# A change to a kernel

A Trainium2 kernel in raw Bass. Each change is traced through the code before it is run; then its result is given, and at the end why.

## The inputs

From the reference program:

~~~python
kernel_name = 'mk_gnn_preln_d2_gnn_r32_c69fe7'
~~~

The reference program's inputs, by name, type and shape:

~~~text
x: float32 [3125, 64]
src: int32 [103125]
dst: int32 [103125]
edge_weight: float32 [103125]
L0_gnn_W: float32 [64, 128]
L0_gnn_bn_gamma: float32 [64]
L0_gnn_bn_beta: float32 [64]
L0_gnn_bn_mean: float32 [64]
L0_gnn_bn_var: float32 [64]
L1_gnn_manifold_weights: float32 [11]
~~~

## The kernel

This version passes the check below. Parts that the changes do not touch are left out, as marked.

~~~python
from contextlib import ExitStack
import concourse.bass as bass
from concourse import mybir
F32 = mybir.dt.float32
F16 = mybir.dt.float16
I32 = mybir.dt.int32
I16 = mybir.dt.int16
ALU = mybir.AluOpType
ACT = mybir.ActivationFunctionType
AX = mybir.AxisListType
N = 3125
C = 64
P = 125
NJ = N // P
E = 103125
T = E // P
G = 11
SLOTS = 3
NG = T // G
BODY = NG // SLOTS
OH = 3
WIDE = 4
BUNDLES = [tuple(range(k, min(k + WIDE, G))) for k in range(0, G, WIDE)]
NB = len(BUNDLES)
PIECES = [(0, 6), (6, G)]
WINDOW = P
TROWS = T // G
Q_UP = 256.0
CHUNK = 500
BPC = CHUNK // P
CHUNKS = [(c * CHUNK, min(CHUNK, N - c * CHUNK)) for c in range(-(-N // CHUNK))]
NC = len(CHUNKS)
LAYERS = 10
UJ = 5
NQ = NJ // UJ
RESIDENT = (1, 4)
STREAMED = (NC - 1) * (NQ - len(RESIDENT))
RING = 3
LN_EPS = 1e-5
BN_EPS = 1e-5
NORM_EPS = 1e-8
W_UP = 512.0
RSQRT_MAGIC = float(0x5F3759DF)
A_HI = 2.0 ** -11
H_UP = 4096.0
UNSCALE = 1.0 / (W_UP * A_HI * H_UP)
def gnn_kernel(nc, x_d, src_d, dst_d, ew_d, w_d, gamma_d, beta_d, mean_d, var_d, mix_d, out_d):
    p_d = nc.dram_tensor("p_rows", (N, C), F32, kind="Internal").ap()
    q_d = nc.dram_tensor("q_rows", (N + 1, C), F32, kind="Internal").ap()
    q16_d = nc.dram_tensor("q_halves", (N, 2 * C), F16, kind="Internal").ap()
    key_d = nc.dram_tensor("key_rows", (T, P), F32, kind="Internal").ap()
    adj_d = nc.dram_tensor("adjacency", (N * N + WIDE * P, 1), F32, kind="Internal").ap()
    adj_rows = adj_d[0:N * N, :].rearrange("(j p d) o -> p j (d o)", p=P, d=N)
    split_d = nc.dram_tensor("split_units", (STREAMED, P, UJ * 2 * CHUNK), F16, kind="Internal").ap()
    ctx = ExitStack()
    with ctx:
        def sb(name, shape, dt):
            return ctx.enter_context(nc.sbuf_tensor(name, shape, dt))
        def sem(name):
            return ctx.enter_context(nc.semaphore(name))
        ps = [ctx.enter_context(nc.psum_tensor(f"bank{b}", [128, 512], F32)) for b in range(8)]
        z_acc = sb("z_acc", [P, NJ, C], F32)
        mix = sb("mix", [P, LAYERS + 1], F32)
        fold = sb("fold", [128, C], F32)
        hh_all = sb("hh_all", [P, 4, NJ, 2 * C], F16)
        hh = [[hh_all[:, 2 * a + s] for s in range(2)] for a in range(2)]
        stage0 = sb("stage0", [P, UJ * CHUNK], F32)
        UNIT = UJ * 2 * CHUNK
        LAST = NJ * 2 * P
        n_res = (NC - 1) * len(RESIDENT)
        ARENA = (n_res + RING) * UNIT + LAST
        arena = sb("arena", [P, ARENA], F16)
        res = [arena[:, k * UNIT:(k + 1) * UNIT].rearrange("p (j h d) -> p j h d", j=UJ, h=2) for k in range(n_res)]
        last_adj = arena[:, n_res * UNIT:n_res * UNIT + LAST].rearrange("p (j h d) -> p j h d", j=NJ, h=2)
        ring = [arena[:, n_res * UNIT + LAST + k * UNIT:n_res * UNIT + LAST + (k + 1) * UNIT]
                .rearrange("p (j h d) -> p j h d", j=UJ, h=2) for k in range(RING)]
        stage = [stage0[:, :]] + [arena[:, a0:a0 + UNIT].bitcast(F32)
                                  for a0 in (ARENA - UNIT, n_res * UNIT, (n_res - 1) * UNIT)]
        at = [0]
        def carve(shape, dt):
            n = 1
            for s in shape:
                n *= s
            halves = n if dt in (F16, I16) else 2 * n
            at[0] += at[0] % 2
            v = arena[:, at[0]:at[0] + halves]
            at[0] += halves
            assert at[0] <= ARENA
            v = v if dt == F16 else v.bitcast(dt)
            if len(shape) == 2:
                v = v.rearrange("p (a b) -> p a b", b=shape[1])
            return v
        src_f = carve([T], F32)
        dst_f = carve([T], F32)
        w_up = carve([T], F32)
        key_f = carve([T], F32)
        to_spare = carve([T], F32)
        in_window = carve([T], F32)
        cols = carve([T], F32)
        q_index = carve([T], I32)
        w16 = carve([T, 2], F16)
        window_node = carve([NG], F32)
        first_node = carve([NG], F32)
        first_i = carve([NG], I32)
        outside = carve([1], I32)
        inside = carve([1], F32)
        iota16 = carve([N + 1], I16)
        onehot = [carve([N + 1], F16) for _ in range(OH)]
        ident = carve([P], F32)
        ones = carve([P], F32)
        before = carve([WIDE, P], F16)
        iota_sq = carve([P], I32)
        spare_i = carve([1], I32)
        spare_f = carve([1], F32)
        row_f = carve([1], F32)
        rows_at = at[0]
        keyrow = [carve([G, P], F32) for _ in range(SLOTS)]
        dstrow = [carve([G, P], I32) for _ in range(SLOTS)]
        rows = [arena[:, rows_at + k * 2 * G * P:rows_at + (k + 1) * 2 * G * P].bitcast(F32)
                .rearrange("p (a b) -> p a b", b=P) for k in range(6)]
        src_row_i, dst_row_i, w_row, src_row, dst_row, key_row = rows
        src_row_i, dst_row_i = src_row_i.bitcast(I32), dst_row_i.bitcast(I32)
        pick_dst = [carve([G, P], F16) for _ in range(SLOTS)]
        REP = sum(len(b) * (len(b) + 1) // 2 * P for b in BUNDLES)
        repeat = carve([REP], F16)
        count = [carve([G], F32) for _ in range(SLOTS)]
        shift = carve([G], F32)
        src_x = [carve([G], I32) for _ in range(SLOTS)]
        q_x = carve([G], I32)
        adj_x = [carve([G], I32) for _ in range(SLOTS)]
        src_c = [carve([G], F32) for _ in range(SLOTS)]
        key_c = carve([G], F32)
        node_c = carve([1], F32)
        w16_c = [carve([G, 2], F16) for _ in range(SLOTS)]
        later = [carve([2 * G], F32) for _ in range(SLOTS)]
        w_sum = [carve([G], F32) for _ in range(SLOTS)]
        q_window = [carve([2 * C], F16) for _ in range(SLOTS)]
        gathers_at = at[0]
        p_g = [carve([G, C], F32) for _ in range(SLOTS)]
        msg = [carve([G, C], F32) for _ in range(SLOTS)]
        norm_s, norm_c = (hh_all[:, k].rearrange("p j c -> p (j c)").bitcast(F32).rearrange("p (j c) -> p j c", c=C)
                          for k in (2, 3))
        h0t = arena[:, gathers_at:gathers_at + 2 * N].bitcast(F32)
        assert at[0] >= gathers_at + 2 * N
        msg16 = [carve([G, 2 * C], F16) for _ in range(SLOTS)]
        zeros = carve([N], F32)
        zeros16 = carve([128 + CHUNK], F16)
        pq = hh_all[:, 0:2].rearrange("p a j c -> p (a j c)").bitcast(F32).rearrange("p (j c) -> p j c", c=2 * C)
        q16 = hh_all[:, 2]
        w_nat = carve([2 * C], F32)
        w_t = carve([2 * C], F32)
        w_fold = carve([2 * C], F32)
        bn = carve([4, C], F32)
        inv = carve([C], F32)
        bias = carve([C], F32)
        halves_sb = [sb(f"halves_sb{k}", [128, CHUNK], F32) for k in range(2)]
        stat = [sb(f"stat{k}", [P, NJ], F32) for k in range(4)]
        square = sb("square", [P, BPC * C], F32)
        h_new = sb("h_new", [P, BPC * C], F32)
        n_sq = [sb(f"n_sq{k}", [P, BPC], F32) for k in range(2)]
        n_eps = [sb(f"n_eps{k}", [P, BPC], F32) for k in range(2)]
        n_tanh = [sb(f"n_tanh{k}", [P, BPC], F32) for k in range(2)]
        factor = [sb(f"factor{k}", [P, BPC], F32) for k in range(2)]
        iota_fold = halves_sb[1][:, 0:C].bitcast(I32)
        fold_b = halves_sb[0][:, 0:C]
        edges_loaded, x_loaded, bn_loaded, mix_loaded, w_loaded = (
            sem(n) for n in ("edges_loaded", "x_loaded", "bn_loaded", "mix_loaded", "w_loaded"))
        iotas_ready, ident_ready, zeros_ready = sem("iotas_ready"), sem("ident_ready"), sem("zeros_ready")
        zero_filled = sem("zero_filled")
        key_ready, rows_turned, columns_copied, columns_ready, key_stored = (
            sem(n) for n in ("key_ready", "rows_turned", "columns_copied", "columns_ready", "key_stored"))
        firsts_ready, firsts_spread, inside_ready, inside_summed, windows_ready = (
            sem(n) for n in ("firsts_ready", "firsts_spread", "inside_ready", "inside_summed", "windows_ready"))
        window_made, window_out = sem("window_made"), sem("window_out")
        q_ready, q_step, q_landed = sem("q_ready"), sem("q_step"), sem("q_landed")
        h0_ready, h0_turned, h0t_copied = sem("h0_ready"), sem("h0_turned"), sem("h0t_copied")
        w_turned, w_folded, pq_made, pq_ready, pq_stored = (
            sem("w_turned"), sem("w_folded"), sem("pq_made"), sem("pq_ready"), sem("pq_stored"))
        dve_step = sem("dve_step")
        keyrow_loaded = [sem(f"keyrow_loaded{s}") for s in range(SLOTS)]
        gathered = [sem(f"gathered{s}") for s in range(SLOTS)]
        keyrow_free, bundles_begun, groups_begun, repeat_ready, repeat_out, prep_ready = (
            sem("keyrow_free"), sem("bundles_begun"), sem("groups_begun"), sem("repeat_ready"), sem("repeat_out"), sem("prep_ready"))
        scattered = sem("scattered")
        pre_ready, msg_hi_ready, msg_ready = sem("pre_ready"), sem("msg_hi_ready"), sem("msg_ready")
        msg_done = sem("msg_done")
        pq_copied = sem("pq_copied")
        onehot_ready, onehot_free = sem("onehot_ready"), sem("onehot_free")
        out0_ready, out0_copied, out0_turned, out0_added = (
            sem("out0_ready"), sem("out0_copied"), sem("out0_turned"), sem("out0_added"))
        h1_ready = sem("h1_ready")
        adj_loaded = [sem(f"adj_loaded{k}") for k in range(len(stage))]
        adj_hi_ready, adj_split, stage_free = sem("adj_hi_ready"), sem("adj_split"), sem("stage_free")
        unit_stored = [sem(f"unit_stored{k}") for k in range(2)]
        streamed = [sem(f"streamed{k}") for k in range(RING)]
        unit_used = sem("unit_used")
        product_ready, bank_free, turned, squared, eps_ready, tanh_ready, new_ready, hi_ready, hh_ready = (
            sem(n) for n in ("product_ready", "bank_free", "turned", "squared", "eps_ready", "tanh_ready",
                             "new_ready", "hi_ready", "hh_ready"))
        out_stored = sem("out_stored")
        block = ctx.enter_context(nc.Block())
        units = [(c, q) for c in range(NC - 1) for q in range(NQ)]
        streamed_of = {}
        resident_of = {}
        for c, q in units:
            if q in RESIDENT:
                resident_of[c, q] = len(resident_of)
            else:
                streamed_of[c, q] = len(streamed_of)
        SPLITS = [(c, q, UJ * q, UJ) for c, q in units] + [(NC - 1, 0, 0, 20), (NC - 1, 1, 20, 5)]
        STAGE = [k % len(stage) if k < len(SPLITS) - 4 else k % 2 for k in range(len(SPLITS))]
        def split_out(c, q):
            if c == NC - 1:
                return last_adj[:, 20 * q:20 + 5 * q]
            return res[resident_of[c, q]] if (c, q) in resident_of else ring[streamed_of[c, q] % 2]
        @block.sync
        def _(sp):
# ... lines 218 to 221 left out
            sp.dma_start(w_nat[0:C, :], w_d).then_inc(w_loaded, 16)
            for k, dram in enumerate((gamma_d, beta_d, mean_d, var_d)):
                sp.dma_start(bn[:, k, :], dram.partition_broadcast(P)).then_inc(bn_loaded, 16)
            sp.dma_start(mix[:], mix_d.partition_broadcast(P)).then_inc(mix_loaded, 16)
# ... lines 226 to 230 left out
            sp.wait_ge(zeros_ready, 1)
            sp.dma_start(q_d[N:N + 1, :], zeros[0:1, 0:C]).then_inc(pq_stored, 16)
            sp.dma_start(q16_d.rearrange("(j p) c -> p j c", p=P), q16).then_inc(pq_stored, 16)
            sp.wait_ge(pq_stored, 64)
# ... lines 235 to 237 left out
            key_flat = key_d.rearrange("t p -> (t p)")
            with sp.Fori(0, BODY) as i:
                for s in range(SLOTS):
                    g = i * SLOTS + s
                    node = sp.value_load(first_i[0:1, bass.ds(g, 1)], min_val=0, max_val=N - WINDOW)
                    sp.wait_ge(keyrow_free, g + 1)
                    for p0, p1 in PARTS:
                        sp.dma_start(keyrow[s][p0:p1].rearrange("p a b -> p (a b)"),
                                     key_flat[bass.ds(g * (G * P), G * P)].partition_broadcast(p1 - p0)
                                     ).then_inc(keyrow_loaded[s], 16)
                        sp.dma_start(dstrow[s][p0:p1].rearrange("p a b -> p (a b)"),
                                     dst_d[bass.ds(g * (G * P), G * P)].partition_broadcast(p1 - p0)
                                     ).then_inc(keyrow_loaded[s], 16)
                    sp.wait_ge(window_out, g * 2 + 2)
                    sp.dma_start(q_window[s][0:WINDOW, :], q16_d[bass.ds(node, WINDOW), :]).then_inc(keyrow_loaded[s], 16)
            sp.wait_ge(scattered, 16 * T + 16)
            for k, (c, q, j0, nj) in enumerate(SPLITS):
                d0, nd = CHUNKS[c]
                if k == 1:
                    sp.wait_ge(out0_ready, 1)
                if STAGE[k] in STAGE[:k]:
                    sp.wait_ge(stage_free, max(m for m in range(k) if STAGE[m] == STAGE[k]) + 1)
                for p0, p1 in PARTS:
                    sp.dma_start(stage[STAGE[k]][p0:p1, 0:nj * nd].rearrange("p (j d) -> p j d", d=nd),
                                 adj_rows[p0:p1, j0:j0 + nj, d0:d0 + nd]).then_inc(adj_loaded[STAGE[k]], 16)
            sp.wait_ge(unit_stored[0], 32 * (STREAMED - STREAMED // 2))
            sp.wait_ge(unit_stored[1], 32 * (STREAMED // 2))
            sp.wait_ge(stage_free, len(SPLITS))
            sp.wait_ge(unit_used, RING + STREAMED)
            def stream(i, r0):
                for v in range(STREAMED):
                    sp.wait_ge(unit_used, i * (2 * STREAMED) + (r0 * STREAMED + v + 1))
                    for p0, p1 in PARTS:
                        sp.dma_start(ring[v % RING][p0:p1].rearrange("p j h d -> p (j h d)"),
                                     split_d[v, p0:p1]).then_inc(streamed[v % RING], 16)
            stream(0, 1)
            with sp.Fori(0, LAYERS // 2 - 1) as i:
                stream(i, 2)
                stream(i, 3)
            sp.wait_ge(hh_ready, NC * (LAYERS + 1))
            sp.dma_start(out_d.rearrange("(j p) c -> p j c", p=P), z_acc[:]).then_inc(out_stored, 16)
            sp.wait_ge(out_stored, 16)
        @block.gpsimd
        def _(pool):
            nc.gpsimd.iota(iota16, pattern=[[1, N + 1]], base=0, channel_multiplier=0).then_inc(iotas_ready, 1)
            nc.gpsimd.iota(iota_sq, pattern=[[1, P]], base=0, channel_multiplier=-1).then_inc(iotas_ready, 1)
            nc.gpsimd.iota(spare_i, pattern=[[1, 1]], base=N * N, channel_multiplier=1).then_inc(iotas_ready, 1)
            nc.gpsimd.iota(iota_fold, pattern=[[1, C]], base=0, channel_multiplier=-1).then_inc(iotas_ready, 1)
            pool.sem_inc(bundles_begun, 2 * NB)
            pool.wait_ge(zeros_ready, 1)
            nc.gpsimd.dma_start(adj_d[N * N:N * N + WIDE * P, :].rearrange("(p a) o -> p (a o)", a=WIDE), zeros[:, 0:WIDE]
                                ).then_inc(scattered, 16)
            pool.wait_ge(pq_stored, 64)
            pool.wait_ge(windows_ready, 1)
            some_outside = pool.value_load(outside[0:1, 0:1], min_val=0, max_val=E)
            def group(i, s):
                pool.wait_ge(prep_ready, i * SLOTS + (s + 1))
                pool.sem_inc(groups_begun, 1)
                for bundle in BUNDLES:
                    for k in bundle:
                        nc.gpsimd.indirect_dma_start(
                            out=p_g[s][:, k, :], out_offset=None, in_=p_d,
                            in_offset=bass.IndirectOffsetOnAxis(ap=src_x[s][:, k:k + 1], axis=0)
                        ).then_inc(gathered[s], 16)
                    if bundle == BUNDLES[0]:
                        pool.wait_ge(zero_filled, 32 * NJ)
                    pool.wait_ge(scattered, i * (SLOTS * G * 16) + (s * G + bundle[0]) * 16 + 16)
                    pool.sem_inc(bundles_begun, 1)
                    for k in bundle:
                        nc.gpsimd.indirect_dma_start(
                            out=adj_d, out_offset=bass.IndirectOffsetOnAxis(ap=adj_x[s][:, k:k + 1], axis=0),
                            in_=w_sum[s][:, k:k + 1], in_offset=None, compute_op=ALU.add).then_inc(scattered, 16)
                g = i * SLOTS + s
                with pool.If(some_outside > 0):
                    nc.gpsimd.tensor_copy(q_x, q_index[:, bass.ds(g * G, G)]).then_inc(q_step, 1)
                    pool.wait_ge(q_step, g + 1)
                    pool.wait_ge(gathered[s], i * (16 * G) + 16 * G)
                    pool.sem_inc(groups_begun, 1)
                    for k in range(G):
                        nc.gpsimd.indirect_dma_start(
                            out=p_g[s][:, k, :], out_offset=None, in_=q_d,
                            in_offset=bass.IndirectOffsetOnAxis(ap=q_x[:, k:k + 1], axis=0),
                            compute_op=ALU.add).then_inc(q_landed, 16)
                    pool.wait_ge(q_landed, g * (16 * G) + 16 * G)
                pool.sem_inc(q_ready, 1)
            with nc.gpsimd.Fori(0, BODY) as i:
                for s in range(SLOTS):
                    group(i, s)
        @block.scalar
        def _(act):
            act.sem_inc(window_out, 2 * SLOTS)
            act.wait_ge(zeros_ready, 1)
            for j in range(NJ):
                if j == NJ // 2:
                    act.wait_ge(keyrow_loaded[1], 80)
                for p0, p1 in PARTS:
                    nc.scalar.dma_start(adj_rows[p0:p1, j, :], zeros[p0:p1]).then_inc(zero_filled, 16)
            def window_rows(g, s, piece):
                k0, k1 = PIECES[piece]
                act.wait_ge(window_made, g * 2 + (piece + 1))
                if piece == 0:
                    nc.scalar.activation(later[s], ps[7][0:P, REP_AT:REP_AT + 2 * G], ACT.Copy).then_inc(repeat_out, 1)
                nc.scalar.activation(msg[s][:, k0:k1, :],
                                     ps[7][0:P, 0:(k1 - k0) * C].rearrange("p (k c) -> p k c", c=C),
                                     ACT.Copy, scale=1.0 / Q_UP).then_inc(window_out, 1)
            def message(g, s):
                act.wait_ge(pre_ready, g + 1)
                nc.scalar.activation(msg[s], msg[s], ACT.Silu).then_inc(msg_done, 1)
                act.wait_ge(msg_done, g + 1)
                nc.scalar.activation(msg16[s][:, :, 0:C], msg[s], ACT.Copy).then_inc(msg_hi_ready, 1)
            for g in range(2):
                window_rows(g, g, 0)
                window_rows(g, g, 1)
            with nc.scalar.Fori(0, BODY - 1) as i:
                for s in range(SLOTS):
                    message(i * SLOTS + s, s)
                    window_rows(i * SLOTS + (s + 2), (s + 2) % SLOTS, 0)
                    window_rows(i * SLOTS + (s + 2), (s + 2) % SLOTS, 1)
            for s in range(SLOTS):
                g = (BODY - 1) * SLOTS + s
                message(g, s)
                if g + 2 < NG:
                    window_rows(g + 2, (s + 2) % SLOTS, 0)
                    window_rows(g + 2, (s + 2) % SLOTS, 1)
            act.wait_ge(out0_ready, 1)
            for c, (d0, nd) in enumerate(CHUNKS):
                if c >= 2:
                    act.wait_ge(out0_turned, c - 1)
                nc.scalar.activation(halves_sb[c % 2][:, 0:nd], ps[c][:, 0:nd], ACT.Copy).then_inc(out0_copied, 1)
            def high_half(k):
                c, q, j0, nj = SPLITS[k]
                nd = CHUNKS[c][1]
                act.wait_ge(adj_loaded[STAGE[k]], 32 * STAGE[:k + 1].count(STAGE[k]))
                if (c, q) in streamed_of and streamed_of[c, q] >= 2:
                    v = streamed_of[c, q]
                    act.wait_ge(unit_stored[v % 2], 32 * (v // 2))
                    act.wait_ge(unit_used, RING + v - 1)
                if k == len(SPLITS) - 3:
                    act.wait_ge(stage_free, k - 1)
                nc.scalar.activation(split_out(c, q)[:, :, 0, :],
                                     stage[STAGE[k]][:, 0:nj * nd].rearrange("p (j d) -> p j d", d=nd),
                                     ACT.Copy, scale=A_HI).then_inc(adj_hi_ready, 1)
            def store_unit(k):
                if SPLITS[k][:2] in streamed_of:
                    v = streamed_of[SPLITS[k][:2]]
                    act.wait_ge(adj_split, k + 1)
                    for p0, p1 in PARTS:
                        nc.scalar.dma_start(split_d[v, p0:p1],
                                            ring[v % 2][p0:p1].rearrange("p j h d -> p (j h d)")
                                            ).then_inc(unit_stored[v % 2], 16)
            high_half(0)
            high_half(1)
            act.wait_ge(h1_ready, 1)
            nc.scalar.activation(hh[0][0][:, :, 0:C], norm_c, ACT.Copy, scale=H_UP).then_inc(hi_ready, 1)
            act.wait_ge(hh_ready, NC)
            act.sem_inc(bank_free, NC)
            store_unit(0)
            def new_values(i, r0, c):
                d0, nd = CHUNKS[c]
                kk = r0 * NC + c
                k = i * (2 * NC) + kk
                b = kk % 2
                w = nd // P * C
                act.wait_ge(product_ready, k + 1)
                nc.scalar.activation(halves_sb[b][:, 0:nd], ps[ACC[c]][:, 0:nd], ACT.Copy,
                                     scale=UNSCALE).then_inc(bank_free, 1)
                act.wait_ge(turned, k + 1)
                nc.scalar.activation(square[:, 0:w], ps[TURN[c]][0:P, 0:w], ACT.Square).then_inc(squared, 1)
                act.wait_ge(eps_ready, k + 1)
                nc.scalar.activation(n_tanh[b][:, 0:nd // P], n_eps[b][:, 0:nd // P], ACT.Tanh).then_inc(tanh_ready, 1)
                act.wait_ge(new_ready, k + 1)
                nc.scalar.activation(hh[1 - r0 % 2][0][:, d0 // P:(d0 + nd) // P, 0:C],
                                     h_new[:, 0:w].rearrange("p (j c) -> p j c", c=C), ACT.Copy,
                                     scale=H_UP).then_inc(hi_ready, 1)
# ... lines 412 to 417 left out
            for c in range(NC):
                new_values(0, 1, c)
            with nc.scalar.Fori(0, LAYERS // 2 - 1) as i:
                for r0 in (2, 3):
                    for c in range(NC):
                        new_values(i, r0, c)
        @block.vector
        def _(dve):
            done = [0]
            def link(ins):
                done[0] += 1
                ins.then_inc(dve_step, 1)
                dve.wait_ge(dve_step, done[0])
            def rsqrt(did, y, t, v):
                yi = y.bitcast(I32)
                did(nc.vector.tensor_scalar(yi, v.bitcast(I32), 1, None, ALU.logical_shift_right))
                did(nc.vector.tensor_scalar(yi, yi, -1.0, RSQRT_MAGIC, ALU.mult, ALU.add))
                for _ in range(3):
                    did(nc.vector.scalar_tensor_tensor(out=t, in0=y, scalar=-0.5, in1=y, op0=ALU.mult, op1=ALU.mult))
                    did(nc.vector.tensor_tensor(t, t, v, ALU.mult))
                    did(nc.vector.scalar_tensor_tensor(out=y, in0=t, scalar=1.5, in1=y, op0=ALU.add, op1=ALU.mult))
            def layernorm_relu(x, out, sq):
                mean, var, neg, rstd = (s[:, :] for s in stat)
                wide = (lambda v: v.unsqueeze(2).to_broadcast([P, NJ, C]))
                link(nc.vector.tensor_reduce(out=mean, in_=x, axis=AX.X, op=ALU.add))
                link(nc.vector.tensor_scalar(neg, mean, -1.0 / C, None, ALU.mult))
                link(nc.vector.tensor_tensor(out, x, wide(neg), ALU.add))
                link(nc.vector.tensor_tensor(sq, out, out, ALU.mult))
                link(nc.vector.tensor_reduce(out=var, in_=sq, axis=AX.X, op=ALU.add))
                link(nc.vector.tensor_scalar(neg, var, 1.0 / C, LN_EPS, ALU.mult, ALU.add))
                rsqrt(link, rstd, mean, neg)
                link(nc.vector.tensor_tensor(sq, out, wide(rstd), ALU.mult))
                return nc.vector.tensor_scalar(out, sq, 0.0, None, ALU.max)
            dve.sem_inc(keyrow_free, SLOTS)
            dve.sem_inc(onehot_ready, 1)
            nc.vector.memset(zeros, 0.0).then_inc(zeros_ready, 1)
            nc.vector.memset(zeros16, 0.0).then_inc(zeros_ready, 1)
            dve.wait_ge(x_loaded, 16)
# ... lines 456 to 461 left out
            link(nc.vector.tensor_copy(spare_f, spare_i))
            nc.vector.tensor_scalar(row_f, spare_f, -float(N * N), None, ALU.add)
            nc.vector.tensor_scalar(fold_b, iota_fold, -float(C), None, ALU.is_equal)
            link(nc.vector.tensor_scalar(fold[:], iota_fold, 0.0, None, ALU.is_equal))
            link(nc.vector.tensor_tensor(fold[:], fold[:], fold_b, ALU.add))
# ... lines 467 to 470 left out
            link(nc.vector.scalar_tensor_tensor(
                out=key_row[0:TROWS].rearrange("q a p -> q (a p)"),
                in0=src_row[0:TROWS].rearrange("q a p -> q (a p)"), scalar=float(N),
                in1=dst_row[0:TROWS].rearrange("q a p -> q (a p)"), op0=ALU.mult, op1=ALU.add))
            dve.sem_inc(key_ready, 1)
            for n, column in enumerate((src_f, dst_f, w_up)):
                for half, (a0, a1) in enumerate(((0, 6), (6, G))):
                    dve.wait_ge(rows_turned, 2 * n + half + 1)
                    nc.vector.tensor_copy(column[:, a0 * TROWS:a1 * TROWS],
                                          ps[2 * (n % 2) + half][0:P, 0:(a1 - a0) * TROWS]
                                          ).then_inc(columns_copied, 1)
            dve.wait_ge(columns_copied, 6)
            link(nc.vector.scalar_tensor_tensor(out=key_f, in0=src_f, scalar=float(N), in1=dst_f,
                                                op0=ALU.mult, op1=ALU.add))
            dve.sem_inc(columns_ready, 1)
            link(nc.vector.tensor_scalar(w_up, w_up, W_UP, None, ALU.mult))
            link(nc.vector.tensor_copy(w16[:, :, 0], w_up))
            link(nc.vector.tensor_tensor(w16[:, :, 1], w_up, w16[:, :, 0], ALU.subtract))
            link(nc.vector.tensor_scalar(to_spare, key_f, -1.0, spare_f, ALU.mult, ALU.add))
            for n in range(1, WIDE):
                own = to_spare.rearrange("p (g k) -> p g k", k=G)[:, :, n:G:WIDE]
                last = nc.vector.tensor_scalar(own, own, float(n * P), None, ALU.add)
            link(last)
            dve.wait_ge(firsts_spread, 1)
            link(nc.vector.tensor_scalar(first_node, ps[4][0:P, 0:NG], float(N - WINDOW), None, ALU.min))
            nc.vector.tensor_copy(first_i, first_node)
            nc.vector.tensor_scalar(window_node, first_node, row_f, None, ALU.add)
            grouped = (lambda v: v.rearrange("p (g k) -> p g k", k=G))
            link(nc.vector.tensor_tensor(grouped(cols), grouped(dst_f),
                                         first_node.unsqueeze(2).to_broadcast([P, NG, G]), ALU.subtract))
            link(nc.vector.tensor_scalar(in_window, cols, 0.0, None, ALU.is_ge))
            link(nc.vector.scalar_tensor_tensor(out=in_window, in0=cols, scalar=float(WINDOW), in1=in_window,
                                                op0=ALU.is_lt, op1=ALU.mult))
            link(nc.vector.tensor_scalar(cols, dst_f, -1.0, float(N), ALU.mult, ALU.add))
            link(nc.vector.tensor_tensor(cols, cols, in_window, ALU.mult))
            link(nc.vector.tensor_tensor(q_index, cols, dst_f, ALU.add))
            link(nc.vector.tensor_reduce(out=inside, in_=in_window, axis=AX.X, op=ALU.add))
            dve.sem_inc(inside_ready, 1)
            dve.wait_ge(inside_summed, 1)
            link(nc.vector.tensor_scalar(outside, ps[5][0:P, 0:1], -1.0, float(E), ALU.mult, ALU.add))
            dve.sem_inc(windows_ready, 1)
            dve.wait_ge(bn_loaded, 64)
            link(nc.vector.tensor_scalar(bias, bn[:, 3, :], BN_EPS, None, ALU.add))
            rsqrt(link, inv, bn[:, 3, :], bias)
            link(nc.vector.tensor_tensor(inv, inv, bn[:, 0, :], ALU.mult))
            link(nc.vector.tensor_tensor(bias, inv, bn[:, 2, :], ALU.mult))
            link(nc.vector.tensor_tensor(bias, bn[:, 1, :], bias, ALU.subtract))
            dve.wait_ge(w_turned, 1)
            link(nc.vector.tensor_copy(w_t[0:C, :], ps[3][0:C, 0:2 * C]))
            link(nc.vector.tensor_tensor(w_t[0:C, 0:C], w_t[0:C, 0:C], w_t[0:C, C:2 * C], ALU.subtract))
            nc.vector.tensor_tensor(w_fold[0:C, 0:C], w_t[0:C, 0:C], inv[0:C], ALU.mult).then_inc(w_folded, 1)
            nc.vector.tensor_tensor(w_fold[0:C, C:2 * C], w_t[0:C, C:2 * C], inv[0:C], ALU.mult).then_inc(w_folded, 1)
            for c, (d0, nd) in enumerate(CHUNKS):
                dve.wait_ge(h0_turned, c + 1)
                nc.vector.tensor_copy(h0t[0:C, d0:d0 + nd], ps[4 + c % 2][0:C, 0:nd]).then_inc(h0t_copied, 1)
            for c, (d0, nd) in enumerate(CHUNKS):
                dve.wait_ge(pq_made, c + 1)
                nj = nd // P
                got = ps[6 + c % 2][0:P, 0:nj * 2 * C].rearrange("p (j c) -> p j c", c=2 * C)
                nc.vector.tensor_tensor(pq[:, d0 // P:d0 // P + nj, 0:C], got[:, :, 0:C],
                                        bias.unsqueeze(1).to_broadcast([P, nj, C]), ALU.add)
                link(nc.vector.tensor_copy(pq[:, d0 // P:d0 // P + nj, C:2 * C], got[:, :, C:2 * C]))
                dve.sem_inc(pq_copied, 1)
            link(nc.vector.tensor_scalar(q16[:, :, 0:C], pq[:, :, C:2 * C], Q_UP, None, ALU.mult))
            link(nc.vector.scalar_tensor_tensor(out=q16[:, :, C:2 * C], in0=pq[:, :, C:2 * C], scalar=Q_UP,
                                                in1=q16[:, :, 0:C], op0=ALU.mult, op1=ALU.subtract))
            dve.sem_inc(pq_ready, 1)
            base0 = done[0]
            def counted(step0, steps):
                step = [0]
                def did(ins):
                    step[0] += 1
                    assert step[0] <= steps
                    ins.then_inc(dve_step, 1)
                    dve.wait_ge(dve_step, step0 + step[0])
                return did
            def prep_columns(g, slot_turn, s, step0, used_before=True):
                did = counted(step0, 1)
                own = bass.ds(g * G, G)
                dve.wait_ge(bundles_begun, g * NB + 1)
                if used_before:
                    dve.wait_ge(onehot_ready, (g - 2) * G + 1)
                nc.vector.tensor_copy(w16_c[s], w16[:, own, :])
                nc.vector.tensor_copy(src_x[s], src_f[:, own])
                nc.vector.tensor_copy(src_c[s], src_f[:, own])
                nc.vector.tensor_copy(node_c, window_node[:, bass.ds(g, 1)])
                did(nc.vector.tensor_copy(key_c, key_f[:, own]))
                dve.wait_ge(keyrow_loaded[s], slot_turn * 80 + 80)
            def prep_repeats(s, tiles):
                at = 0
                for bundle in BUNDLES:
                    for n, k in enumerate(bundle):
                        w = (n + 1) * P
                        if k in tiles:
                            nc.vector.scalar_tensor_tensor(
                                out=repeat[:, at:at + w],
                                in0=keyrow[s][:, bundle[0]:k + 1, :].rearrange("p a b -> p (a b)"),
                                scalar=key_c[:, k:k + 1],
                                in1=before[:, WIDE - 1 - n:WIDE, :].rearrange("p a b -> p (a b)"),
                                op0=ALU.is_equal, op1=ALU.mult, accum_out=count[s][:, k:k + 1])
                        at += w
            def prep_window(s, step0):
                counted(step0 + 1, 1)(nc.vector.tensor_scalar(pick_dst[s], dstrow[s], node_c, None, ALU.is_equal))
                dve.sem_inc(keyrow_free, 1)
                dve.sem_inc(repeat_ready, 1)
            def prep_scatter(g, s, step0):
                did = counted(step0 + 2, 4)
                own = bass.ds(g * G, G)
                did(nc.vector.scalar_tensor_tensor(out=shift, in0=count[s], scalar=1.0, in1=to_spare[:, own],
                                                   op0=ALU.min, op1=ALU.mult))
                did(nc.vector.tensor_tensor(adj_x[s], shift, key_f[:, own], ALU.add))
                dve.wait_ge(repeat_out, g + 1)
                did(nc.vector.tensor_reduce(out=shift, in_=later[s].rearrange("p (k h) -> p k h", h=2), axis=AX.X, op=ALU.add))
                did(nc.vector.tensor_tensor(w_sum[s], w_up[:, own], shift, ALU.add))
                dve.sem_inc(prep_ready, 1)
            def onehot_rows(g, s, tiles):
                for k in tiles:
                    dve.wait_ge(onehot_free, g * G + (k + 1))
                    nc.vector.tensor_scalar(onehot[(s * G + k) % OH], iota16, src_c[s][:, k:k + 1], None,
                                            ALU.is_equal).then_inc(onehot_ready, 1)
# ... lines 591 to 610 left out
            S = 6
            for g in range(2):
# ... lines 613 to 615 left out
                prep_scatter(g, g, base0 + S * g)
            with nc.vector.Fori(0, BODY - 1) as i:
                for s in range(SLOTS):
                    use(i * SLOTS + s, i, s, (i * SLOTS + (s + 2), i + (s + 2) // SLOTS, (s + 2) % SLOTS,
                                              i * (S * SLOTS) + (base0 + S * (s + 2))))
            for s in range(SLOTS):
                g = (BODY - 1) * SLOTS + s
                use(g, g // SLOTS, s, (g + 2, (g + 2) // SLOTS, (s + 2) % SLOTS, base0 + S * (g + 2))
                    if g + 2 < NG else None)
            done[0] = base0 + S * NG
            for c, (d0, nd) in enumerate(CHUNKS):
                nj = nd // P
                v = z_acc[:, d0 // P:d0 // P + nj, :]
                dve.wait_ge(out0_turned, c + 1)
                nc.vector.tensor_tensor(v, v, ps[c][0:P, 0:nj * C].rearrange("p (j c) -> p j c", c=C),
                                        ALU.add).then_inc(out0_added, 1)
            dve.wait_ge(out0_added, NC)
# ... lines 633 to 642 left out
            def low_halves(c):
                for k, (cc, q, j0, nj) in enumerate(SPLITS):
                    if cc != c:
                        continue
                    nd = CHUNKS[c][1]
                    dve.wait_ge(adj_hi_ready, k + 1)
                    o = split_out(c, q)
                    nc.vector.scalar_tensor_tensor(out=o[:, :, 1, :], in0=o[:, :, 0, :], scalar=-1.0 / A_HI,
                                                   in1=stage[STAGE[k]][:, 0:nj * nd].rearrange("p (j d) -> p j d", d=nd),
                                                   op0=ALU.mult, op1=ALU.add).then_inc(adj_split, 1)
                    dve.wait_ge(adj_split, k + 1)
                    dve.sem_inc(stage_free, 1)
            base1 = done[0]
            STEPS = 17
            def new_values(i, r0, c):
                d0, nd = CHUNKS[c]
                kk = r0 * NC + c
                k = i * (2 * NC) + kk
                b = kk % 2
                nj = nd // P
                w = nj * C
                layer = i * 2 + (r0 + 1)
                step = [0]
                def did(ins):
                    step[0] += 1
                    ins.then_inc(dve_step, 1)
                    dve.wait_ge(dve_step, i * (2 * NC * STEPS) + (base1 + kk * STEPS + step[0]))
                new = h_new[:, 0:w].rearrange("p (j c) -> p j c", c=C)
                n_s, n_e, n_t, f = (v[b][:, 0:nj] for v in (n_sq, n_eps, n_tanh, factor))
                dve.wait_ge(squared, k + 1)
                did(nc.vector.tensor_reduce(out=n_s, in_=square[:, 0:w].rearrange("p (j c) -> p j c", c=C),
                                            axis=AX.X, op=ALU.add))
                rsqrt(did, f, n_e, n_s)
                did(nc.vector.tensor_tensor(n_t, f, n_s, ALU.mult))
# ... lines 677 to 681 left out
                nc.vector.tensor_tensor(new, ps[TURN[c]][0:P, 0:w].rearrange("p (j c) -> p j c", c=C),
                                        f.unsqueeze(2).to_broadcast([P, nj, C]), ALU.mult).then_inc(new_ready, 1)
                dve.wait_ge(new_ready, k + 1)
                zc = z_acc[:, d0 // P:d0 // P + nj, :]
                nc.vector.scalar_tensor_tensor(out=zc, in0=new, scalar=mix[:, bass.ds(layer, 1)], in1=zc,
                                               op0=ALU.mult, op1=ALU.add)
                dve.wait_ge(hi_ready, k + 2)
                own = hh[1 - r0 % 2][0][:, d0 // P:d0 // P + nj, :]
                did(nc.vector.scalar_tensor_tensor(out=own[:, :, C:2 * C], in0=new, scalar=H_UP,
                                                   in1=own[:, :, 0:C], op0=ALU.mult, op1=ALU.subtract))
                did(nc.vector.tensor_scalar(hh[1 - r0 % 2][1][:, d0 // P:d0 // P + nj, :], own, A_HI, None, ALU.mult))
                dve.sem_inc(hh_ready, 1)
                assert step[0] == STEPS
# ... lines 695 to 699 left out
            for c in range(NC):
                new_values(0, 1, c)
            with nc.vector.Fori(0, LAYERS // 2 - 1) as i:
                for r0 in (2, 3):
                    for c in range(NC):
                        new_values(i, r0, c)
        @block.tensor
        def _(pe):
            pe.wait_ge(ident_ready, 1)
            pe.wait_ge(key_ready, 1)
            for n, row in enumerate((src_row, dst_row, w_row)):
                for half, (a0, a1) in enumerate(((0, 6), (6, G))):
                    if n == 2:
# ... lines 713 to 764 left out
            def window_rows(g, s, piece):
                k0, k1 = PIECES[piece]
                for k in range(k0, k1):
                    for h in range(2):
                        last = nc.tensor.matmul(ps[7][0:P, (k - k0) * C:(k - k0 + 1) * C], pick_dst[s][0:WINDOW, k, :],
                                                q_window[s][0:WINDOW, h * C:(h + 1) * C], start=(h == 0), stop=(h == 1))
                last.then_inc(window_made, 1)
            def second_piece(g, s):
                pe.wait_ge(window_out, g * 2 + (1 + 2 * SLOTS))
                window_rows(g, s, 1)
            def add_messages(g, s, tiles):
                pe.wait_ge(msg_ready, g + 1)
                for k in tiles:
                    pe.wait_ge(onehot_ready, g * G + (k + 2))
                    for c, (d0, nd) in enumerate(CHUNKS):
                        last = nc.tensor.matmul(ps[c][:, 0:nd], msg16[s][:, k, :],
                                                onehot[(s * G + k) % OH][:, d0:d0 + nd], start=False, stop=False)
                    last.then_inc(onehot_free, 1)
            def group(g, s, ahead):
                n = (s + 2) % SLOTS
                add_messages(g, s, range(0, 7))
                if ahead:
                    pe.wait_ge(window_out, g * 2 + (4 + 2 * SLOTS))
                    sum_repeats(g + 2, n)
                    window_rows(g + 2, n, 0)
                add_messages(g, s, range(7, 9))
                if ahead:
                    second_piece(g + 2, n)
                add_messages(g, s, range(9, G))
# ... lines 794 to 816 left out
            def turn(c, k, b):
                pe.wait_ge(bank_free, k + (NC + 1))
                for u in range(CHUNKS[c][1] // P):
                    last = nc.tensor.matmul(ps[TURN[c]][0:P, u * C:(u + 1) * C], halves_sb[b][:, u * P:(u + 1) * P],
                                            fold[:], start=True, stop=True)
                last.then_inc(turned, 1)
            def multiply(i, r0):
                for c, (d0, nd) in enumerate(CHUNKS):
                    kk = r0 * NC + c
                    k = i * (2 * NC) + kk
                    pe.wait_ge(bank_free, k + (NC + 1 - (3 if 3 <= c < NC - 1 else 4 if c < 3 else NC)))
                    for j in range(NJ):
                        if c == 0 and j % BPC == 0:
# ... lines 830 to 858 left out
PARTS = ((0, 112), (112, P))
REP_AT = 400
ACC = [0, 1, 2, 0, 1, 2, 3]
TURN = [4, 5, 6, 4, 5, 6, 7]
_INS = ['x', 'src', 'dst', 'edge_weight', 'L0_gnn_W', 'L0_gnn_bn_gamma', 'L0_gnn_bn_beta', 'L0_gnn_bn_mean',
        'L0_gnn_bn_var', 'L1_gnn_manifold_weights']
def kernel(**inputs):
# ... lines 866 to 871 left out
    for name in _INS:
        a = _np.ascontiguousarray(inputs[name])
        arrays[f"in_{name}_dram"] = a
        args.append(nc.dram_tensor(f"in_{name}_dram", a.shape, _mybir.dt.from_np(a.dtype), kind="ExternalInput").ap())
    args.append(nc.dram_tensor("out_0_dram", (N, C), _mybir.dt.float32, kind="ExternalOutput").ap())
# ... lines 877 to 880 left out
~~~

## The check

Each version is built for the chip and then run in the instruction-level simulator with its race detector on. The run must end, and the outputs must be finite and agree with the reference within bounds. A version can fail by a data race, a semaphore race, a deadlock, NaN or inf, wrong values, a read of memory that it has not written, or a refusal by the build. The simulator fills memory that was never written with NaN and refuses most reads of bytes that still belong to an earlier tile.

## Change 1, to the kernel above

~~~diff
--- before.py
+++ after.py
@@ -104,6 +104,8 @@
         first_i = carve([NG], I32)
         outside = carve([1], I32)
         inside = carve([1], F32)
+        beyond = carve([1], I32)
+        last_first = carve([1], F32)
         iota16 = carve([N + 1], I16)
         onehot = [carve([N + 1], F16) for _ in range(OH)]
         ident = carve([P], F32)
@@ -166,7 +168,8 @@
         edges_loaded, x_loaded, bn_loaded, mix_loaded, w_loaded = (
             sem(n) for n in ("edges_loaded", "x_loaded", "bn_loaded", "mix_loaded", "w_loaded"))
         iotas_ready, ident_ready, zeros_ready = sem("iotas_ready"), sem("ident_ready"), sem("zeros_ready")
-        zero_filled = sem("zero_filled")
+        first_zeros, other_zeros = sem("first_zeros"), sem("other_zeros")
+        ALL_OTHER = 32 * (NQ * (NC - 2) + 1)
         key_ready, rows_turned, columns_copied, columns_ready, key_stored = (
             sem(n) for n in ("key_ready", "rows_turned", "columns_copied", "columns_ready", "key_stored"))
         firsts_ready, firsts_spread, inside_ready, inside_summed, windows_ready = (
@@ -290,6 +293,10 @@
             pool.wait_ge(pq_stored, 64)
             pool.wait_ge(windows_ready, 1)
             some_outside = pool.value_load(outside[0:1, 0:1], min_val=0, max_val=E)
+            some_beyond = pool.value_load(beyond[0:1, 0:1], min_val=0, max_val=E + N)
+            pool.wait_ge(first_zeros, 32 * NQ)
+            with pool.If(some_beyond > 0):
+                pool.wait_ge(other_zeros, ALL_OTHER)
             def group(i, s):
                 pool.wait_ge(prep_ready, i * SLOTS + (s + 1))
                 pool.sem_inc(groups_begun, 1)
@@ -299,8 +306,6 @@
                             out=p_g[s][:, k, :], out_offset=None, in_=p_d,
                             in_offset=bass.IndirectOffsetOnAxis(ap=src_x[s][:, k:k + 1], axis=0)
                         ).then_inc(gathered[s], 16)
-                    if bundle == BUNDLES[0]:
-                        pool.wait_ge(zero_filled, 32 * NJ)
                     pool.wait_ge(scattered, i * (SLOTS * G * 16) + (s * G + bundle[0]) * 16 + 16)
                     pool.sem_inc(bundles_begun, 1)
                     for k in bundle:
@@ -323,15 +328,22 @@
             with nc.gpsimd.Fori(0, BODY) as i:
                 for s in range(SLOTS):
                     group(i, s)
+                pool.wait_ge(other_zeros, ALL_OTHER)
         @block.scalar
         def _(act):
             act.sem_inc(window_out, 2 * SLOTS)
             act.wait_ge(zeros_ready, 1)
-            for j in range(NJ):
-                if j == NJ // 2:
-                    act.wait_ge(keyrow_loaded[1], 80)
-                for p0, p1 in PARTS:
-                    nc.scalar.dma_start(adj_rows[p0:p1, j, :], zeros[p0:p1]).then_inc(zero_filled, 16)
+            for c, (d0, nd) in enumerate(CHUNKS):
+                for q in range(NQ if c < NC - 1 else 1):
+                    if (c, q) == (3, 0):
+                        act.wait_ge(keyrow_loaded[1], 80)
+                    if (c, q) > (3, 1):
+                        act.wait_ge(other_zeros, 32 * (NQ * (c - 1) + q - 1))
+                    j0, nj = (UJ * q, UJ) if c < NC - 1 else (0, NJ)
+                    for p0, p1 in PARTS:
+                        nc.scalar.dma_start(adj_rows[p0:p1, j0:j0 + nj, d0:d0 + nd],
+                                            zeros[p0:p1, 0:nj * nd].rearrange("p (j d) -> p j d", d=nd)
+                                            ).then_inc(first_zeros if c == 0 else other_zeros, 16)
             def window_rows(g, s, piece):
                 k0, k1 = PIECES[piece]
                 act.wait_ge(window_made, g * 2 + (piece + 1))
@@ -508,6 +520,9 @@
             dve.sem_inc(inside_ready, 1)
             dve.wait_ge(inside_summed, 1)
             link(nc.vector.tensor_scalar(outside, ps[5][0:P, 0:1], -1.0, float(E), ALU.mult, ALU.add))
+            link(nc.vector.tensor_reduce(out=last_first, in_=first_node[:, 0:SLOTS], axis=AX.X, op=ALU.max))
+            link(nc.vector.tensor_scalar(last_first, last_first, -float(CHUNK - WINDOW), 0.0, ALU.add, ALU.max))
+            link(nc.vector.tensor_tensor(beyond, last_first, outside, ALU.add))
             dve.sem_inc(windows_ready, 1)
             dve.wait_ge(bn_loaded, 64)
             link(nc.vector.tensor_scalar(bias, bn[:, 3, :], BN_EPS, None, ALU.add))
~~~

### Trace

1. The diff, hunk by hunk.
 - Arena: `beyond` [1] I32 and `last_first` [1] F32 are carved, so everything after them moves by 4 halves.
 - Semaphores: `zero_filled` becomes `first_zeros` and `other_zeros`, with the constant `ALL_OTHER`.
 - Pool prologue: a `value_load` of `beyond`, a wait on `first_zeros`, and a conditional wait on `other_zeros`.
 - Pool `group`: the wait on `zero_filled` before the first bundle's scatter is removed.
 - Pool loop: a wait on `other_zeros` at the end of each trip.
 - Scalar: the zero fill of `adj_rows` is cut by destination column chunk, with new throttle waits on `other_zeros`.
 - Vector: three instructions compute `beyond`.

2. Arena space. The limit is (12 + 3) * 5000 + 6250 = 81250 halves.
 - The T-long columns, `w16` and the NG columns take 15300 halves, and the small scalars bring this to about 15308.
 - `iota16` and three `onehot` bring it to about 27812, the squares and spares to about 29070, `keyrow` and `dstrow` to about 45570, `pick_dst` and `repeat` to about 52950.
 - The small per-group buffers reach about 53930, `p_g`, `msg` and `msg16` about 66600, both zero buffers about 73480, and weights and bias about 75020.
 - That stays under 81250. It also stays under `ARENA - UNIT` = 76250, where `stage[1]` starts, so the shift creates no new overlap.

3. Does the new fill cover the adjacency once?
 - N = 3125 gives NC = 7 chunks: six of 500 columns and one of 125. NQ = 5.
 - For c = 0..5, five DMA pairs take j ranges of 5. For c = 6, one pair takes all 25 j.
 - The source `zeros[p0:p1, 0:nj * nd]` reads 2500 or 3125 elements, and `zeros` has 3125. The pieces are disjoint and complete.

4. Totals.
 - `first_zeros`: 5 q * 2 parts * 16 = 160 = `32 * NQ`.
 - `other_zeros`: chunks 1..5 give 25 pairs and chunk 6 one pair, so 26 * 32 = 832. `ALL_OTHER` = 32 * (5 * 5 + 1) = 832. Both full-count waits agree with what is issued.

5. Vector lines. `first_node[:, 0:SLOTS]` is written and linked before use, and `outside` is linked just above.
 - `last_first` = max(max first_node - 375, 0). `beyond` adds `outside`, at most 2625 + 103125, below the stated E + N.
 - Each line is linked, and `dve.sem_inc(windows_ready, 1)` follows them. Pool waits on `windows_ready` before its `value_load`. Every byte is written before it is read, and the operands lie in SBUF, which VectorE may use.

6. May first-trip scatters hit columns still being zeroed?
 - Key = src * N + dst, so the column is dst. `outside` = 0 means every edge lies in its group's window of 125.
 - `beyond` = 0 also gives first_node <= 375 for groups 0, 1 and 2, hence dst <= 499, inside chunk 0, which `first_zeros` >= 160 covers. If `beyond` is positive, Pool waits for all 832.
 - Redirected duplicates go to N * N and above, which the fill does not touch; that area is covered by the initial 16 of `scattered`.
 - This rests on overlap being judged by actual addresses. Scatters of one bundle already run side by side on `out=adj_d` with only a wait at the bundle start, which fits that reading. Trip 1 onwards follows `pool.wait_ge(other_zeros, ALL_OTHER)`.

7. Can Scalar and Pool block each other?
 - Scalar stops at (3, 0) on `keyrow_loaded[1]` >= 80. Sync supplies 64 + 16 for g = 1, needing `keyrow_free` >= 2 (initially 3) and `window_out` >= 4 (initially 6). Neither needs a Pool group.
 - If Pool sits in the conditional wait, Scalar still reaches (6, 0). No cycle appears in the printed lines.

8. Does `zeros` stay intact until the fill is done? Its region is first reused by the split phase, which follows Sync's wait for `scattered` at 16 * T + 16. Later trips' scatters follow the 832 wait, so the fill's reads are ordered first.

9. The throttle: `if (c, q) > (3, 1): act.wait_ge(other_zeros, 32 * (NQ * (c - 1) + q - 1))`.
 - First trip at (3, 2): target 32 * (10 + 1) = 352. Already issued on `other_zeros`: chunks 1 and 2 (10 pairs), (3, 0) and (3, 1), so 12 pairs, 384.
 - Middle trip (4, 0): target 32 * 14 = 448; issued 15 pairs, 480.
 - Last trip (6, 0): target 768; issued 25 pairs, 800.
 - Each wait is therefore one pair short of everything outstanding.

10. Which increments meet 352? All 24 DMAs may be in flight with no wait between the first twenty, and the last four follow only the `keyrow_loaded[1]` wait. Any set of increments summing to 352 will do: the first 22 DMAs, or a set in which (3, 1) has landed and (3, 0) has not, or a mixture of partial counts.
 - The Trainium skill's page on DMA says that completion is not FIFO per issuing engine and that two DMAs in flight on one semaphore let an intermediate value pass before the earlier has landed; it asks for one semaphore per in-flight slot.

11. Could a data dependence make this harmless? The wait is only pacing: no bytes are read behind it, and Pool uses the full 832, so values do not suffer. But the wait itself can be met by different increments, which the check counts as a fault of its own.

12. Do the kernel's other waits have this shape? `unit_stored[v % 2]` at 32 * (v // 2) for v = 2 asks 32, with only v = 0 issued on that semaphore. `adj_loaded[STAGE[k]]` is per stage, reloaded only after `stage_free`. `scattered` is awaited for everything Pool has issued. `pq_stored` is awaited at 64 in full. The printed DMA waits all ask for the whole outstanding amount; the throttle is the exception.

13. Weighing. The sizes, the `beyond` test, the totals and the absence of a cycle hold. The remaining fault is the throttle at (3, 2), reached on every run before the adjacency is finished, on a semaphore shared by DMAs that nothing orders. The scatter against `other_zeros` is a lesser risk, closed by address. The forecast is a semaphore race report; the doubt is whether the detector treats one queue's completions as ordered.

Verdict before the run: it fails with a semaphore race (chance of passing: 27 in 100).

### Result

The version failed with a semaphore race.

~~~text
SemaphoreRace: Activation (I-1045) waits for semaphore $109 other_zeros >= 352, which can be met by Activation (I-1019) (incremented it to 16), Activation (I-1020) (incremented it to 32), Activation (I-1021) (incremented it to 48), Activation (I-1022) (incremented it to 64), Activation (I-1023) (incremented it to 80), Activation (I-1024) (incremented it to 96), Activation (I-1025) (incremented it to 112), Activation (I-1026) (incremented it to 128), Activation (I-1027) (incremented it to 144), Activation (I-1028) (incremented it to 160), Activation (I-1029) (incremented it to 176), Activation (I-1030) (incremented it to 192), Activation (I-1031) (incremented it to 208), Activation (I-1032) (incremented it to 224), Activation (I-1033) (incremented it to 240), Activation (I-1034) (incremented it to 256), Activation (I-1035) (incremented it to 272), Activation (I-1036) (incremented it to 28
~~~

## Trying a fix

Steps 9 and 10 found this fault: the Activation wait I-1045 for `other_zeros` >= 352 is the throttle at (3, 2), with 384 already issued from I-1019 on. The message is cut at I-1036. The repair must make every throttle target equal the whole issued amount.

~~~diff
--- before.py
+++ after.py
@@ -339,5 +339,5 @@
                         act.wait_ge(keyrow_loaded[1], 80)
                     if (c, q) > (3, 1):
-                        act.wait_ge(other_zeros, 32 * (NQ * (c - 1) + q - 1))
+                        act.wait_ge(other_zeros, 32 * (NQ * (c - 1) + q))
                     j0, nj = (UJ * q, UJ) if c < NC - 1 else (0, NJ)
                     for p0, p1 in PARTS:
~~~

The targets become 384 at (3, 2), 480 at (4, 0) and 800 at (6, 0), each exactly what was issued, and later increments follow the wait. The fill pieces after (3, 1) now go one pair at a time, and no other engine is needed, so no cycle appears. The remaining risk is a hidden data race between first-trip scatters and the unfinished zero pieces, should the detector not judge them by address. The side-by-side scatters suggest that it does. Chance of passing: 86 in 100.

The patched version passed the check.

The run confirms that full-amount targets at the throttle satisfy the check; the patched version was not run on a chip. The patch cures the fault but adds more order than needed: it gives up the overlap of one fill pair with the next from (3, 2) on. "The repair must make every throttle target equal the whole issued amount" holds while the throttle stays and counts on one shared semaphore; two alternating semaphores, each awaited in full, could keep that overlap.

## Why change 1 failed

The rule that decides the case is the checker's: a wait must not be meetable by different sets of increments that nothing orders. Before the change Scalar's fill had no wait on its own completions, and `zero_filled` was awaited only by Pool, for its full total, 32 * NJ.

On a chip the failing wait, by the code, only paces the queue: Scalar reads nothing that the fill wrote, and Pool still waits for all 832.

The trace in hindsight. The forecast before the run was right, and steps 9 and 10 decided it. Step 11 correctly kept values out of the fault. The pass of the patched version, which leaves the `beyond` test and the chunked fill as they were, agrees with step 6 on scatters beside the unfinished fill, though whether the inputs gave `beyond` = 0, so that the two could overlap, is not printed. For the simulator only, it also bears out steps 2 and 7 on space and blocking. Step 13's doubt about whether one queue's completions count as ordered is settled by the message. Step 12 covers printed waits only.

To carry over. When a change adds a pacing wait on a semaphore shared by several DMAs in flight, compare the value asked with everything issued on that semaphore by then; if less is asked than issued, different completions can meet it, unless the increments that the wait does not count are ordered after those that it counts. Asking for the full amount, with every later increment ordered after the wait, removes that, and alternating semaphores with full-count waits removes it while work stays in flight.
